# A change to a kernel

A Trainium2 kernel in raw Bass. Each change is traced through the code before it is run; then its result is given, and at the end why.

## The inputs

From the reference program:

~~~python
kernel_name = 'mk_early_fusion_d1_tok_img1024_r4_4797b3'
~~~

The reference program's inputs, by name, type and shape:

~~~text
x: float32 [16, 3, 96, 96]
txt: float32 [16, 128, 256]
L0_tok_W_lin: float32 [256, 768]
L0_tok_b_lin: float32 [256]
L0_tok_class_token: float32 [1, 1, 256]
L0_tok_position_embeddings: float32 [1, 37, 256]
L0_attn_Wq: float32 [256, 256]
L0_attn_Wk: float32 [256, 64]
L0_attn_Wv: float32 [256, 64]
L0_attn_Wo: float32 [256, 256]
L0_ffn_w1: float32 [1024, 256]
L0_ffn_conv_w: float32 [1024, 1, 3]
L0_ffn_conv_b: float32 [1024]
L0_ffn_w2: float32 [256, 1024]
~~~

## The kernel

This version passes the check below. Parts that the changes do not touch are left out, as marked.

~~~python
import numpy as np
from contextlib import ExitStack
import concourse.bass as bass
from concourse import mybir
F32 = mybir.dt.float32
BF16 = mybir.dt.bfloat16
F32R = mybir.dt.float32r
U16 = mybir.dt.uint16
I8 = mybir.dt.int8
ALU = mybir.AluOpType
ACT = mybir.ActivationFunctionType
AX = mybir.AxisListType
B = 16
CH, IMG, PATCH = 3, 96, 16
# ... lines 15 to 17 left out
SEQ = 1 + NPATCH + TXT
D = 256
HQ, HKV, HD = 16, 4, 16
REP = HQ // HKV
HALF_WINDOW = 32
HID = 1024
LN_EPS = 1e-5
QMAX = 127.0
CLIP_MIN = 1e-5
MAGIC = 12582912.0
NEG = -1e30
PAIRS = B // 2
T = 2 * SEQ
NT = 3
TT = T // NT
KD = D // 128
MH = HID // 128
QB = 30
NB = T // QB
QP = REP * QB
KW = QB + 2 * HALF_WINDOW
# ... lines 39 to 41 left out
VS = 2 * HD
QK = HKV * HD
# ... lines 44 to 50 stand in the diff
NPIX = B * GRID * IMG
FIRST_B = 4
FIRST_PIX = FIRST_B * GRID * IMG
FIRST_HALF = 128 * PATCH + HALFP
NTOK = B * NPATCH
TOKT = -(-NTOK // 128)
LAST_TOK = NTOK - 128 * (TOKT - 1)
# ... lines 58 to 60 left out
def tok_pieces(s):
    out = []
    for b in range(B):
        lo, hi = max(NPATCH * b, 128 * s), min(NPATCH * (b + 1), 128 * (s + 1))
        if lo < hi:
            t, row = ((0, 1), (1, SEQ - TT + 1))[b % 2]
            out.append((lo - 128 * s, hi - lo, b // 2, t, row + lo - NPATCH * b))
    return out
def tok_tiles(n):
    return [s for s in range(TOKT) if any(p[2] == n for p in tok_pieces(s))]
C_ID = 0
C_REST = 128
C_ROPE = C_REST
C_KVM = C_ROPE + NT * 2 * HD
C_MAGIC = C_KVM + HKV
C_HOT = C_MAGIC + 1
C_END = C_HOT + 128 + NPATCH
V_PARTS = [(j, t) for j in range(NB) for t in range(NT)
# ... lines 79 to 84 stand in the diff
TURN_K = (-7, -3)
SCORES = tuple(Q * j for j in range(NB))
SHIFT = tuple(Q * j + 4 for j in range(NB))
TURN_P = tuple(Q * j + 6 for j in range(NB))
CONTEXT = tuple(Q * j + 8 for j in range(NB))
CTX_END = [CONTEXT[js[-1]] for js in GROUPS]
TURN_CTX = tuple(q + 3 for q in CTX_END)
SELECT = tuple(q + 7 for q in CTX_END)
# ... lines 93 to 101 stand in the diff
KEEP_K = (-6, -2)
EXP = tuple(Q * j + 4 for j in range(NB))
# ... lines 104 to 114 stand in the diff
ADD_ATT = tuple(q + 12 for q in CTX_END)
VAR2 = (61,)
# ... lines 117 to 139 stand in the diff
    c = np.zeros((128, C_END), np.float32)
    c[:, C_ID:C_ID + 128] = np.eye(128, dtype=np.float32)
    for kv in range(HKV):
        for part in range(2):
            c[QK * part + HD * kv:QK * part + HD * (kv + 1), C_KVM + kv] = 1.0
    c[:, C_MAGIC] = MAGIC
    at = np.arange(C_END - C_HOT)
    c[at % NPATCH, C_HOT + at] = 1.0
# ... lines 148 to 165 left out
def build(nc, x, txt, w_lin, b_lin, cls, pos, wq, wk, wv, wo, w1, conv_w, conv_b, w2, consts, maskbits, out):
    with ExitStack() as ctx:
        def sb(name, shape, dt=F32):
            return ctx.enter_context(nc.sbuf_tensor(name, shape, dt))
        def sem(name):
            return ctx.enter_context(nc.semaphore(name))
        def sems(name, n):
            return [sem(f"{name}{k}") for k in range(n)]
        def carve(region, offset, rows, shape, dt=F32):
            size = int(np.prod(shape))
            cols = {F32: size, BF16: size // 2, I8: size // 4}[dt]
            view = region[0:rows, offset:offset + cols]
            if dt != F32:
                view = view.bitcast(dt)
            names = "abcd"[:len(shape)]
            if len(shape) > 1:
                view = view.rearrange(f"p ({' '.join(names)}) -> p {' '.join(names)}", **dict(zip(names, shape)))
            return view, offset + cols
        cst = sb("cst", [128, C_END])
        ident = cst[:, C_ID:C_ID + 128]
        rope_tab = cst[0:TT, C_ROPE:C_KVM].rearrange("p (t s h) -> p t s h", t=NT, s=2)
        kvmask = cst[:, C_KVM:C_KVM + HKV]
        magic = cst[:, C_MAGIC:C_MAGIC + 1]
# ... lines 189 to 192 left out
        ones = sb("ones", [128, 128])
        half_neg = sb("half_neg", [TT, NT])
        wqk = sb("wqk", [128, KD, QKC + QK])
        wo_sb = sb("wo_sb", [128, 2, D])
        cw = sb("cw", [128, MH, 3])
        cb = sb("cb", [128, MH])
        w1T = sb("w1T", [128, KD, HID])
        w2T = sb("w2T", [128, MH, D], BF16)
        w1s = sb("w1s", [128, 1])
        w2s = sb("w2s", [128, 1])
        wabs = sb("wabs", [128, 2])
        wstat = sb("wstat", [128, 8])
# ... lines 205 to 212 stand in the diff
        diag, at = carve(shared, at, TT, [T])
        w1n = sb("w1n", [128, MH, D])
        w2n = sb("w2n", [128, 2, HID])
        lin = sb("lin", [128, MH * D])
        wlin, at = carve(lin, 0, 128, [2, CH * PATCH * PATCH])
        w1q, at = carve(lin, 0, 128, [MH, D], BF16)
        w2q, at = carve(lin, at, 128, [2, HID], BF16)
        wlT = sb("wlT", [KROWS, HALFP, D])
        posb = sb("posb", [POSR, D])
        clsb = sb("clsb", [1, 2, D])
        wq_in = sb("wq_in", [128, KD, QC])
        wv_in = sb("wv_in", [128, KD, QK])
        tokp = sb("tokp", [128, 2, D])
# ... lines 226 to 230 left out
        xn = sb("xn", [TT, NT, D])
        xnT = sb("xnT", [128, KD, T])
        qk = sb("qk", [TT, NT, QKC + QK])
# ... lines 234 to 236 left out
        qsp = sb("qsp", [TT, NT, ROW])
        q_hl = [sb(f"q_hl{i}", [128, T, REP]) for i in range(2)]
        kbd = [sb(f"kbd{i}", [128, 2, HKV, T]) for i in range(2)]
        vw = [sb(f"vw{i}", [KW, NB, VS, HKV]) for i in range(2)]
        mx = sb("mx", [QP, 4, HKV])
        pr = sb("pr", [QP, 3, HKV * KW])
# ... lines 243 to 251 left out
        am1 = sb("am1", [TT, 4, NT])
        xT_hi = sb("xT_hi", [128, KD, T])
        xT_lo = sb("xT_lo", [128, KD, T])
        am2 = sb("am2", [TT, 4, NT])
# ... lines 256 to 261 stand in the diff
        img_in, img_rest = sems("img_in", CH), sems("img_rest", CH)
        txt_first, txt_rest = sem("txt_first"), sem("txt_rest")
        tok_in = sems("tok_in", TOKT)
        cls_made, cls_moved = sem("cls_made"), sem("cls_moved")
        zeroed, v_ones = sem("zeroed"), sem("v_ones")
        identb_made, neg_made = sem("identb_made"), sem("neg_made")
        wl_turned, wl_kept, wl_kept2 = sem("wl_turned"), sem("wl_kept"), sem("wl_kept2")
        wq_ordered = sem("wq_ordered")
        tok_summed, tok_kept = sem("tok_summed"), sem("tok_kept")
        w_absed, w_sumall, w_ternary, w_turned, w_kept = (sem(s) for s in (
            "w_absed", "w_sumall", "w_ternary", "w_turned", "w_kept"))
        setup_chain = sem("setup_chain")
        stats1, aggr1, var1, rstd1, xn_made = (sem(s) for s in ("stats1", "aggr1", "var1", "rstd1", "xn_made"))
        xn_turned, xn_kept = sem("xn_turned"), sem("xn_kept")
        qk_done, qk_kept = sem("qk_done"), sem("qk_kept")
        rope_parts, roped, q_high, q_split = sems("rope_parts", NT), sems("roped", NT), sems("q_high", NT), sems("q_split", NT)
        q_turned, q_kept, k_turned, k_kept = sem("q_turned"), sem("q_kept"), sem("k_turned"), sem("k_kept")
        v_in = sems("v_in", 2)
        scored, maxed, shifted, exped = sem("scored"), sem("maxed"), sem("shifted"), sem("exped")
        p_turned, p_kept, ctx_done = sem("p_turned"), sem("p_kept"), sem("ctx_done")
        ctx_kept, ctx_turned, sums_inv, ctx_normed = (sem(s) for s in (
            "ctx_kept", "ctx_turned", "sums_inv", "ctx_normed"))
        ctx_picked, sel_kept, wo_done, h1_made = sem("ctx_picked"), sem("sel_kept"), sem("wo_done"), sem("h1_made")
        stats2, aggr2, var2, rstd2, xn2_made = (sem(s) for s in ("stats2", "aggr2", "var2", "rstd2", "xn2_made"))
        max1, clip1, scale1, undo1, x_rounded, xs_made = (sem(s) for s in (
            "max1", "clip1", "scale1", "undo1", "x_rounded", "xs_made"))
# ... lines 288 to 295 stand in the diff
        out_v = out.rearrange("(n b) s d -> n (b s) d", b=2).rearrange("n (t p) d -> n p t d", t=NT)
        txt_v = txt.rearrange("(n b) s d -> b s n d", b=2)
# ... lines 298 to 310 left out
        def wait_inputs(eng, n):
# ... lines 312 to 314 left out
            eng.wait_ge(cls_made, 1)
            eng.wait_ge(cls_moved, 16)
            for s in tok_tiles(n):
                eng.wait_ge(tok_in[s], 16 * len(tok_pieces(s)))
        block = ctx.enter_context(nc.Block())
        @block.sync
        def _(sp):
# ... lines 322 to 372 left out
            sp.wait_ge(stored, 16 * PAIRS)
        @block.gpsimd
        def _(pool):
# ... lines 376 to 381 left out
            nc.gpsimd.memset(ones[:, :], 1.0).then_inc(v_ones, 1)
# ... lines 383 to 386 left out
            def norm1(n):
# ... lines 388 to 391 left out
                for t in range(NT):
                    o = nc.gpsimd.tensor_scalar(xn[:, t, :], h[:, n, t, :], mv1[:, t, 0:1], rs1[:, t:t + 1],
                                                ALU.subtract, ALU.mult)
                o.then_inc(xn_made, 1)
            def rope(n, t):
                heads = HQ + HKV
# ... lines 398 to 405 stand in the diff
                nc.gpsimd.tensor_tensor(rsn[:, :].rearrange("p (h d) -> p h d", h=heads), q_v,
                                        rope_tab[:, t, 1, :].unsqueeze(1).to_broadcast([TT, heads, HD]),
                                        ALU.mult).then_inc(rope_parts[t], 1)
                pool.wait_ge(rope_parts[t], n + 1)
                for e in range(2):
                    o = nc.gpsimd.tensor_tensor(qkr[:, e::2], rc[:, e::2], rsn[:, 1 - e::2], ALU.add)
                o.then_inc(roped[t], 1)
                pool.wait_ge(roped[t], n + 1)
                if n:
                    pool.wait_ge(q_turned if t < NT - 1 else k_turned, NT * n if t < NT - 1 else 2 * n)
                    if t < NT - 1:
                        pool.wait_ge(k_turned, 2 * n)
                r_v = qkr[:, :].rearrange("p (g c) -> p g c", c=QK)
                s_v = qsp[:, t, 0:2 * QKC].rearrange("p (g a c) -> p g a c", a=2, c=QK)
                nc.gpsimd.tensor_scalar(s_v[:, :, 0, :].bitcast(F32R), r_v, 1.0, 1.0, ALU.mult, ALU.mult)
                nc.gpsimd.tensor_scalar(qsp[:, t, 2 * QKC:].bitcast(F32R), qkr[:, QC:], 1.0, 1.0,
                                        ALU.mult, ALU.mult).then_inc(q_high[t], 1)
                pool.wait_ge(q_high[t], n + 1)
                nc.gpsimd.tensor_tensor(s_v[:, :, 1, :].bitcast(F32R), r_v, s_v[:, :, 0, :],
                                        ALU.subtract).then_inc(q_split[t], 1)
            def norm2(n):
# ... lines 427 to 429 left out
                pool.wait_ge(rstd2, n + 1)
                for t in range(NT):
# ... lines 432 to 453 stand in the diff
            lin_v = w_lin.rearrange("(t p) f -> t p f", p=128)
            for t in range(2):
                act.dma_start(wlin[:, t, :], lin_v[t]).then_inc(wlin_in, 16)
            act.dma_start(clsb[:, 0, :], cls[0, :, :]).then_inc(cls_in, 16)
            act.dma_start(clsb[:, 1, :], pos[0, 0:1, :]).then_inc(cls_in, 16)
            act.dma_start(posb[0:NPATCH, :], pos[0, 1:, :]).then_inc(pos_in, 16)
            act.dma_start(posb[NPATCH:POSR, :], b_lin.unsqueeze(0)).then_inc(pos_in, 16)
# ... lines 461 to 464 left out
            act.dma_start(wqk[:, :, QC:QKC], wk.rearrange("(k p) n -> p k n", p=128)).then_inc(wqk_in, 16)
            act.dma_start(wv_in[:, :, :], wv.rearrange("(k p) n -> p k n", p=128)).then_inc(wqk_in, 16)
            act.dma_start(mask_sb[:, :], maskbits).then_inc(mask_in, 16)
            wo_v = wo.rearrange("(v c e h) d -> e c v h d", v=HKV, c=2, e=2)
            for e in range(2):
                for c in range(2):
                    for kv in range(HKV):
                        r0 = QK * e + HD * kv
                        act.dma_start(wo_sb[r0:r0 + HD, c, :], wo_v[e, c, kv]).then_inc(wts_in, 16)
            for s in range(2):
# ... lines 475 to 510 stand in the diff
                g = NB * n + j
                act.wait_ge(shifted, g + 1)
                if g >= 3:
                    act.wait_ge(p_turned, g - 2)
                nc.scalar.activation(pr[:, g % 3, :], S_BANKS[g % 2][0:QP, 0:HKV * KW], ACT.Exp,
                                     scale=HD ** -0.5).then_inc(exped, 1)
            def keep_p(n, j):
# ... lines 518 to 521 left out
                nc.scalar.copy(pT[:, g % 3, :], PT_BANK[0:KW, 0:HKV * QP]).then_inc(p_kept, 1)
            def keep_ctx(n, k):
# ... lines 524 to 527 left out
                nc.scalar.copy(ctxT[:, 0:len(js) * QP], C_BANK[:, 0:len(js) * QP]).then_inc(ctx_kept, 1)
            def keep_sel(n, k):
                js = GROUPS[k]
                act.wait_ge(ctx_picked, NG * n + k + 1)
                if n and k == 0:
# ... lines 533 to 544 stand in the diff
                    act.wait_ge(up_done, MH * n)
                for k in range(KD):
                    o = nc.scalar.copy(xT_hi[:, k, :].bitcast(F32R), Z_BANKS[k][:, 0:T])
                o.then_inc(x_high, 1)
# ... lines 549 to 568 stand in the diff
                if s < 2:
                    nc.scalar.copy(w1T[:, s, :].bitcast(F32R), src).then_inc(w_kept, 1)
                else:
                    nc.scalar.copy(w2T[:, :, (s - 2) * 128:(s - 1) * 128],
                                   src.rearrange("p (m d) -> p m d", m=MH)).then_inc(w_kept, 1)
            for q in range(FIRST, LAST):
# ... lines 575 to 586 left out
                for n, _ in due(q, HIGH_X):
                    high_x(n)
                for n, m in due(q, MID):
                    mid(n, m)
# ... lines 591 to 606 stand in the diff
            def link(o):
                link_count[0] += 1
                o.then_inc(setup_chain, 1)
                dve.wait_ge(setup_chain, link_count[0])
            dve.wait_ge(ident_in, 16)
# ... lines 612 to 648 stand in the diff
                    dve.wait_ge(xn_made, n)
                for t in range(NT):
# ... lines 651 to 653 left out
                for t in range(NT):
                    o = nc.vector.bn_aggr(mv1[:, t, :], st1[:, t, :])
# ... lines 656 to 661 stand in the diff
                if g >= 4:
                    dve.wait_ge(shifted, g - 3)
                nc.vector.tensor_reduce(mx[:, g % 4, :].bitcast(F32R),
                                        S_BANKS[g % 2][0:QP, 0:HKV * KW].rearrange("p (k c) -> p k c", k=HKV),
                                        axis=AX.X, op=ALU.max).then_inc(maxed, 1)
            def norm(n, k):
# ... lines 668 to 670 left out
                nc.vector.reciprocal(rcp[:, 0:cnt * HKV], src[:, :, HD]).then_inc(sums_inv, 1)
                dve.wait_ge(sums_inv, NG * n + k + 1)
                nc.vector.tensor_tensor(ctxn[:, 0:cnt, :].rearrange("p c (v d) -> p (c v) d", d=HD), src[:, :, 0:HD],
                                        rcp[:, 0:cnt * HKV].unsqueeze(2).to_broadcast([QP, cnt * HKV, HD]),
                                        ALU.mult).then_inc(ctx_normed, 1)
            def add_att(n, t):
                dve.wait_ge(wo_done, NT * n + t + 1)
                nc.vector.tensor_tensor(h[:, n, t, :], N_BANK[0:TT, 0:D], h[:, n, t, :], ALU.add).then_inc(h1_made, 1)
                dve.wait_ge(h1_made, NT * n + t + 1)
                nc.vector.bn_stats(st2[:, t, :], h[:, n, t, :]).then_inc(stats2, 1)
            def var_2(n):
# ... lines 682 to 688 left out
                nc.vector.tensor_scalar(ve2[:, :], mv2[:, :, 1], LN_EPS, None, ALU.add).then_inc(var2, 1)
            def max_x(n):
                dve.wait_ge(xn2_made, n + 1)
                if n:
                    dve.wait_ge(x_rounded, n)
                    dve.wait_ge(xs_made, n)
                nc.vector.tensor_reduce(am1[:, 0, :], xn2[:, :, :], axis=AX.X, op=ALU.max,
                                        apply_absolute_value=True).then_inc(max1, 1)
                dve.wait_ge(max1, n + 1)
                nc.vector.tensor_scalar(am1[:, 1, :], am1[:, 0, :], CLIP_MIN, 1.0 / QMAX, ALU.max, ALU.mult).then_inc(clip1, 1)
                dve.wait_ge(clip1, n + 1)
                nc.vector.reciprocal(am1[:, 2, :], am1[:, 1, :]).then_inc(scale1, 1)
                nc.vector.tensor_scalar(am1[:, 3, :], am1[:, 1, :], w1s[0:TT, 0:1], None, ALU.mult).then_inc(undo1, 1)
            def low_x(n):
                dve.wait_ge(x_high, n + 1)
                if n:
                    dve.wait_ge(up_done, MH * n)
                for k in range(KD):
                    o = nc.vector.tensor_tensor(xT_lo[:, k, :].bitcast(F32R), Z_BANKS[k][:, 0:T], xT_hi[:, k, :],
                                                ALU.subtract)
                o.then_inc(x_low, 1)
            def taps(n, m):
                z_v = Z_BANKS[m % 2][:, 0:T].rearrange("p (b s) -> p b s", b=2)
                u_v = u[:, m, :].rearrange("p (b s) -> p b s", b=2)
                dve.wait_ge(mid_tap, MH * n + m + 1)
                nc.vector.scalar_tensor_tensor(out=u_v[:, :, 1:SEQ], in0=z_v[:, :, 0:S1], scalar=cw[:, m, 0:1],
                                               in1=u_v[:, :, 1:SEQ], op0=ALU.mult, op1=ALU.add).then_inc(left_tap, 1)
# ... lines 716 to 734 stand in the diff
                    dve.wait_ge(ffn_added, NT * n)
                nc.vector.tensor_reduce(am2[:, 0, :], Z_BANKS[0][0:TT, 0:NT * 128].rearrange("p (t c) -> p t c", t=NT),
                                        axis=AX.X, op=ALU.max).then_inc(max2, 1)
                dve.wait_ge(max2, n + 1)
                nc.vector.tensor_scalar(am2[:, 1, :], am2[:, 0, :], 2 * CLIP_MIN, 1.0 / QMAX, ALU.max, ALU.mult).then_inc(clip2, 1)
                dve.wait_ge(clip2, n + 1)
                nc.vector.reciprocal(am2[:, 2, :], am2[:, 1, :]).then_inc(scale2, 1)
                nc.vector.tensor_scalar(am2[:, 3, :], am2[:, 1, :], w2s[0:TT, 0:1], None, ALU.mult).then_inc(undo2, 1)
                dve.wait_ge(scale2, n + 1)
                if n:
                    dve.wait_ge(scale_spread, n)
                for t in range(NT):
# ... lines 747 to 759 stand in the diff
                if t == 0:
                    dve.wait_ge(undo2, n + 1)
                nc.vector.scalar_tensor_tensor(out=h[:, n, t, :], in0=Z_BANKS[t % 2][0:TT, 0:D], scalar=am2[:, 3, t:t + 1],
                                               in1=h[:, n, t, :], op0=ALU.mult, op1=ALU.add).then_inc(ffn_added, 1)
            for q in range(FIRST, LAST):
# ... lines 765 to 767 left out
                    norm(n, k)
                for n, t in due(q, ADD_ATT):
# ... lines 770 to 775 stand in the diff
                    max_x(n)
                for n, _ in due(q, LOW_X):
# ... lines 778 to 800 stand in the diff
            pe.wait_ge(wlin_in, 32)
            for s in range(4):
                dt, px0 = s // 2, 4 * (s % 2)
                for n in range(4):
                    o = nc.tensor.transpose(WL_BANKS[s][0:KROWS, n * 128:(n + 1) * 128], wlin[:, dt, px0 + n::HALFP], ident)
                o.then_inc(wl_turned, 1)
            def patch(s):
                rows = 128 if s < TOKT - 1 else LAST_TOK
                if s >= 2:
                    pe.wait_ge(tok_kept, s - 1)
                if s == TOKT - 1:
                    pe.wait_ge(w_kept, 1)
                dst = Z_BANKS[s % 2][0:rows, 0:D]
                for px in range(HALFP):
                    at = HALFP + px + s * 128 * PATCH
                    nc.tensor.matmul(dst, img[:, at:at + PATCH * (rows - 1) + 1:PATCH], wlT[:, px, :],
                                     start=(px == 0), stop=False)
                shift = C_HOT + 128 * s % NPATCH
                nc.tensor.matmul(dst, cst[0:POSR, shift:shift + rows], posb[:, :],
                                 start=False, stop=True).then_inc(tok_summed, 1)
# ... lines 821 to 826 left out
            patch(0)
            pe.wait_ge(wq_ordered, 1)
            def sum_weights():
                pe.wait_ge(w_absed, 2)
                pe.wait_ge(v_ones, 1)
                nc.tensor.matmul(PT_BANK[:, 0:2], ones[:, :], wabs[:, :], start=True, stop=True).then_inc(w_sumall, 1)
            def turn_ternary(s):
                pe.wait_ge(identb_made, 1)
                pe.wait_ge(w_ternary, 1 if s < 2 else 2)
                if s >= 2:
                    pe.wait_ge(w_kept, s - 1)
                pe.wait_ge(tok_kept, min(TOKT, s + 3))
                dst = Z_BANKS[s % 2][:, :].bitcast(BF16)
                for m in range(MH):
                    src = w1q[:, m, s * 128:(s + 1) * 128] if s < 2 else w2q[:, s - 2, m * 128:(m + 1) * 128]
                    o = nc.tensor.transpose(dst[:, m * 128:(m + 1) * 128], src, identb[:, :])
                o.then_inc(w_turned, 1)
            def turn_xn(n, k):
                if k == 0:
# ... lines 846 to 884 stand in the diff
                if j == 0:
                    pe.wait_ge(k_kept, 2 * (n + 1))
# ... lines 887 to 951 left out
            def turn_xs(n):
# ... lines 953 to 955 left out
                else:
                    pe.wait_ge(w_kept, 4)
                    pe.wait_ge(tok_kept, TOKT)
# ... lines 959 to 963 left out
            def up(n, m):
                if m < 2:
                    pe.wait_ge(x_low, n + 1)
                else:
                    pe.wait_ge(conv_done, MH * n + m - 1)
                dst = Z_BANKS[m % 2][:, 0:T]
# ... lines 970 to 973 left out
                o.then_inc(up_done, 1)
# ... lines 975 to 987 stand in the diff
                    o = nc.tensor.matmul(Z_BANKS[t % 2][0:TT, 0:D], gq[:, m, t * TT:(t + 1) * TT], w2T[:, m, :],
                                         start=(m == 0), stop=(m == MH - 1))
                o.then_inc(down_done, 1)
# ... lines 991 to 1052 left out
~~~

## The check

Each version is built for the chip and then run in the instruction-level simulator with its race detector on. The run must end, and the outputs must be finite and agree with the reference within bounds. A version can fail by a data race, a semaphore race, a deadlock, NaN or inf, wrong values, a read of memory that it has not written, or a refusal by the build. The simulator fills memory that was never written with NaN and refuses most reads of bytes that still belong to an earlier tile. The race detector takes semaphore waits and drains, with what follows from them, as order. Queue order serves between TensorE's matmuls and transposes, except in the row-tile case below; on another engine it does not order a compute instruction's write after an earlier compute instruction's read, whatever the distance. It also counts as data races, when nothing orders them, two engines on one PSUM bank and 32-partition quadrant, reads included; two matmuls from different row tiles of one tiling mode into one bank and quadrant; and two Pool instructions in which different Q7 cores both read or both write the same 16 partitions, the cores being counted from each operand's start partition. A wait on an engine's compute instruction covers its earlier compute instructions. Most reads of SBUF or PSUM bytes last written under another tensor's name are refused, padding included.

## Change 1, to the kernel above

~~~diff
--- before.py
+++ after.py
@@ -44,7 +44,6 @@
 QC = REP * QK
 QKC = QC + QK
 ROW = 2 * QKC + QK
-HALFC = MH // 2
 S1 = SEQ - 1
 KROWS = 2 * CH * PATCH
 HALFP = PATCH // 2
@@ -79,6 +78,7 @@
            if key_start(j) < TT * (t + 1) and key_start(j) + KW > TT * t]
 Q = 4
 STEP = Q * NB
+NP = MH // 2
 TURN_XN = (-43, -41)
 PROJECT = (-39, -35, -31)
 TURN_Q = (-27, -19, -11)
@@ -93,9 +93,9 @@
 OUT_PROJ = tuple(q + 11 for q in CTX_END)
 TURN_XS = (74,)
 UP = tuple(80 + 2 * m for m in range(MH))
-TURN_MAX = (104,)
-SPREAD = (106,)
-DOWN = (112, 114, 116)
+TURN_MAX = (107,)
+SPREAD = (109,)
+DOWN = (114, 116, 117)
 KEEP_XN = (-42, -40)
 KEEP_QK = (-38, -34, -30)
 KEEP_Q = (-26, -18, -10)
@@ -104,11 +104,9 @@
 KEEP_P = tuple(Q * j + 6 for j in range(NB))
 KEEP_CTX = tuple(q + 1 for q in CTX_END)
 KEEP_SEL = tuple(q + 8 for q in CTX_END)
-QUANT_X = (68,)
 HIGH_X = (75,)
 MID = tuple(81 + 2 * m for m in range(MH))
-TANH = (90, 97)
-CONV_G = (109, 110)
+TANH = tuple(86 + 4 * p for p in range(NP))
 STATS1 = (-52,)
 MAX_S = tuple(Q * j + 1 for j in range(NB))
 NORM = tuple(q + 4 for q in CTX_END)
@@ -117,23 +115,25 @@
 MAX_X = (66,)
 LOW_X = (76,)
 TAPS = tuple(82 + 2 * m for m in range(MH))
-SILU = (92, 98)
-SCALE2 = (105,)
-QUANT_G = (107, 108)
-ADD_FFN = (113, 115, 117)
+SILU = tuple(88 + 4 * p for p in range(NP))
+MAX_G = tuple(90 + 4 * p for p in range(NP))
+SCALE2 = (108,)
+QUANT_G = (110, 111, 112, 113)
+ADD_FFN = (115, 117, 118)
 NORM1 = (-47,)
 ROPE = (-37, -30, -22)
 NORM2 = (62,)
-DEQUANT_X = (69,)
+QUANT_X = (69,)
+CONV_G = (111, 112, 113, 114)
 LOAD_V = (-33,)
-STORE = (118,)
+STORE = (119,)
 FIRST, LAST = -52, (PAIRS - 1) * STEP + 120
-PATCHES = (-30, 0, 12, 24)
-KEEP_PATCH = (-29, 1, 13, 25)
-ABS_W, TERNARY = (-26, -22), (-14, -6)
-SUM_W = -20
-TURN_W = (2, 14, 26, 34)
-KEEP_W = (3, 15, 27, 35)
+PATCHES = (-29, 3, 11, 19)
+KEEP_PATCH = tuple(q + 1 for q in PATCHES)
+ABS_W, SUM_W = (4, 8), 15
+TERNARY = (18, 22, 26, 30, 34, 38)
+TURN_W = (31, 33, 43, 45)
+KEEP_W = (33, 35, 45, 47)
 def due(q, times):
     return [(n, k) for n in range(PAIRS) for k, t in enumerate(times) if t + STEP * n == q]
 def constants():
@@ -205,8 +205,8 @@
         shared = sb("shared", [128, NPIX + HALFP])
         img = shared[0:KROWS, :]
         u, at = carve(shared, 0, 128, [MH, T])
-        th, at = carve(shared, at, 128, [HALFC, T])
-        gm, at = carve(shared, at, 128, [3, T])
+        th, at = carve(shared, at, 128, [2, 2, T])
+        gm, at = carve(shared, at, 128, [NP + 1, T])
         g8, at = carve(shared, at, 128, [MH, T], I8)
         gq, at = carve(shared, at, 128, [MH, T], BF16)
         xn2, at = carve(shared, at, TT, [NT, D])
@@ -256,6 +256,14 @@
         banks = [ctx.enter_context(nc.psum_tensor(f"bank{k}", [128, 512], F32)) for k in range(8)]
         S_BANKS, PT_BANK, C_BANK, N_BANK, F_BANK, Z_BANKS = banks[0:2], *banks[2:6], banks[6:8]
         WL_BANKS = [*S_BANKS, PT_BANK, C_BANK]
+        def xn_bank(n, k):
+            return F_BANK if n else (F_BANK, C_BANK)[k]
+        def qk_bank(n, t):
+            return F_BANK if n else (N_BANK, PT_BANK, S_BANKS[0])[t]
+        def q_bank(n, t):
+            return F_BANK if n else (S_BANKS[1], F_BANK, C_BANK)[t]
+        def k_bank(n, part):
+            return F_BANK if n else (N_BANK, PT_BANK)[part]
         ident_in, wlin_in, consts_in, pos_in, cls_in, wqk_in = (sem(s) for s in (
             "ident_in", "wlin_in", "consts_in", "pos_in", "cls_in", "wqk_in"))
         wts_in, w12_in, mask_in = sem("wts_in"), sem("w12_in"), sem("mask_in")
@@ -288,8 +296,8 @@
         xs_turned, x_high, x_low = sem("xs_turned"), sem("x_high"), sem("x_low")
         up_done, mid_tap, left_tap, conv_done, tanhed, silued = (sem(s) for s in (
             "up_done", "mid_tap", "left_tap", "conv_done", "tanhed", "silued"))
-        half_maxed, g_maxed, max_turned, max2, clip2, scale2, undo2, diag_made = (sem(s) for s in (
-            "half_maxed", "g_maxed", "max_turned", "max2", "clip2", "scale2", "undo2", "diag_made"))
+        piece_maxed, g_maxed, max_turned, max2, clip2, scale2, undo2, diag_made = (sem(s) for s in (
+            "piece_maxed", "g_maxed", "max_turned", "max2", "clip2", "scale2", "undo2", "diag_made"))
         scale_spread, g_scaled, g_kept, down_done, ffn_added = (sem(s) for s in (
             "scale_spread", "g_scaled", "g_kept", "down_done", "ffn_added"))
         stored = sem("stored")
@@ -398,8 +406,10 @@
                 pool.wait_ge(qk_kept, NT * n + t + 1)
                 if t:
                     pool.wait_ge(q_split[t - 1], n + 1)
+                elif n > 1:
+                    pool.wait_ge(q_split[NT - 1], n)
                 elif n:
-                    pool.wait_ge(q_split[NT - 1], n)
+                    pool.wait_ge(q_split[0], 1)
                 q_v = qk[:, t, 0:QKC].rearrange("p (h d) -> p h d", h=heads)
                 nc.gpsimd.tensor_tensor(rc[:, :].rearrange("p (h d) -> p h d", h=heads), q_v,
                                         rope_tab[:, t, 0, :].unsqueeze(1).to_broadcast([TT, heads, HD]), ALU.mult)
@@ -432,22 +442,36 @@
                     o = nc.gpsimd.tensor_scalar(xn2[:, t, :], h[:, n, t, :], mv2[:, t, 0:1], rs2[:, t:t + 1],
                                                 ALU.subtract, ALU.mult)
                 o.then_inc(xn2_made, 1)
-            def dequant_x(n):
+            def quant_x(n):
+                pool.wait_ge(scale1, n + 1)
+                for t in range(NT):
+                    o = nc.gpsimd.tensor_scalar(xn2[:, t, :], xn2[:, t, :], am1[:, 2, t:t + 1], MAGIC,
+                                                ALU.mult, ALU.add)
+                o.then_inc(x_rounded, 1)
+                pool.wait_ge(undo1, n + 1)
                 pool.wait_ge(x_rounded, n + 1)
-                pool.wait_ge(undo1, n + 1)
                 for t in range(NT):
                     o = nc.gpsimd.tensor_scalar(xn2[:, t, :], xn2[:, t, :], MAGIC, am1[:, 3, t:t + 1],
                                                 ALU.subtract, ALU.mult)
                 o.then_inc(xs_made, 1)
+            def conv_g(n, p):
+                ms = slice(2 * p, 2 * p + 2)
+                pool.wait_ge(g_scaled, NP * n + p + 1)
+                if n:
+                    pool.wait_ge(down_done, NT * n)
+                nc.gpsimd.tensor_copy(gq[:, ms, :], g8[:, ms, :]).then_inc(g_kept, 1)
             for q in range(FIRST, LAST):
                 for n, _ in due(q, NORM1):
                     norm1(n)
                 for n, _ in due(q, NORM2):
                     norm2(n)
-                for n, _ in due(q, DEQUANT_X):
-                    dequant_x(n)
+                for n, _ in due(q, QUANT_X):
+                    quant_x(n)
+                for n, p in due(q, CONV_G):
+                    conv_g(n, p)
                 for n, t in due(q, ROPE):
-                    rope(n, t)
+                    if n or t == 0:
+                        rope(n, t)
         @block.scalar
         def _(act):
             act.dma_start(cst[:, 0:C_REST], consts[:, 0:C_REST]).then_inc(ident_in, 16)
@@ -475,36 +499,43 @@
                 act.wait_ge(wl_turned, 2 * s + 1)
                 nc.scalar.copy(wlT[:, 4 * 0:4, s * 128:(s + 1) * 128],
                                WL_BANKS[2 * s][0:KROWS, :].rearrange("p (x d) -> p x d", x=4)).then_inc(wl_kept, 1)
+            def keep_patch(s):
+                rows = 128 if s < TOKT - 1 else LAST_TOK
+                act.wait_ge(tok_summed, s + 1)
+                if s >= 2:
+                    act.wait_ge(tok_in[s - 2], 16 * len(tok_pieces(s - 2)))
+                nc.scalar.copy(tokp[0:rows, s % 2, :], Z_BANKS[s % 2][0:rows, 0:D]).then_inc(tok_kept, 1)
             act.wait_ge(wqk_in, 16 * 3)
             for k in range(KD):
                 nc.scalar.copy(wqk[:, k, 0:QC].rearrange("p (r v h) -> p v r h", r=REP, v=HKV),
                                wq_in[:, k, :].rearrange("p (v r h) -> p v r h", r=REP, v=HKV))
             nc.scalar.copy(wqk[:, :, QKC:].rearrange("p k (h v) -> p k h v", v=HKV),
                            wv_in[:, :, :].rearrange("p k (v h) -> p k h v", v=HKV)).then_inc(wq_ordered, 1)
+            keep_patch(0)
             act.wait_ge(consts_in, 16)
             def keep_xn(n, k):
                 act.wait_ge(xn_turned, KD * n + k + 1)
                 if n:
                     act.wait_ge(qk_done, NT * n)
-                nc.scalar.copy(xnT[:, k, :], F_BANK[:, 0:T]).then_inc(xn_kept, 1)
+                nc.scalar.copy(xnT[:, k, :], xn_bank(n, k)[:, 0:T]).then_inc(xn_kept, 1)
             def keep_qk(n, t):
                 act.wait_ge(qk_done, NT * n + t + 1)
                 if n:
                     act.wait_ge(rope_parts[t], n)
                     act.wait_ge(v_in[(n - 1) % 2], 16 * len(V_PARTS) * ((n - 1) // 2 + 1))
-                nc.scalar.copy(qk[:, t, :], F_BANK[0:TT, 0:QKC + QK]).then_inc(qk_kept, 1)
+                nc.scalar.copy(qk[:, t, :], qk_bank(n, t)[0:TT, 0:QKC + QK]).then_inc(qk_kept, 1)
             def keep_q(n, t):
                 act.wait_ge(q_turned, NT * n + t + 1)
                 if n >= 2:
                     act.wait_ge(scored, NB * (n - 1))
                 nc.scalar.copy(q_hl[n % 2][:, t * TT:(t + 1) * TT, :].bitcast(F32R),
-                               F_BANK[:, 0:REP * TT].rearrange("p (r c) -> p c r", r=REP)).then_inc(q_kept, 1)
+                               q_bank(n, t)[:, 0:REP * TT].rearrange("p (r c) -> p c r", r=REP)).then_inc(q_kept, 1)
             def keep_k(n, part):
                 act.wait_ge(k_turned, 2 * n + part + 1)
                 if n >= 2:
                     act.wait_ge(scored, NB * (n - 1))
                 for kv in range(HKV):
-                    o = nc.scalar.activation(kbd[n % 2][:, part, kv, :].bitcast(F32R), F_BANK[:, 0:T], ACT.Copy,
+                    o = nc.scalar.activation(kbd[n % 2][:, part, kv, :].bitcast(F32R), k_bank(n, part)[:, 0:T], ACT.Copy,
                                              scale=kvmask[:, kv:kv + 1])
                 o.then_inc(k_kept, 1)
             def exp(n, j):
@@ -533,12 +564,6 @@
                     act.wait_ge(wo_done, NT * n)
                 nc.scalar.copy(ctxP[:, :, js[0] * QB:(js[-1] + 1) * QB],
                                N_BANK[:, 0:len(js) * QP // 2].rearrange("p (q c) -> p c q", c=2)).then_inc(sel_kept, 1)
-            def quant_x(n):
-                act.wait_ge(scale1, n + 1)
-                for t in range(NT):
-                    o = nc.scalar.activation(xn2[:, t, :], xn2[:, t, :], ACT.Identity, bias=magic[0:TT, :],
-                                             scale=am1[:, 2, t:t + 1])
-                o.then_inc(x_rounded, 1)
             def high_x(n):
                 act.wait_ge(xs_turned, n + 1)
                 if n:
@@ -549,20 +574,15 @@
             def mid(n, m):
                 act.wait_ge(up_done, MH * n + m + 1)
                 if n:
-                    act.wait_ge(g_scaled, 2 * (n - 1) + m // HALFC + 1)
+                    act.wait_ge(g_scaled, NP * (n - 1) + m // 2 + 1)
                 nc.scalar.activation(u[:, m, :], Z_BANKS[m % 2][:, 0:T], ACT.Identity, bias=cb[:, m:m + 1],
                                      scale=cw[:, m, 1:2]).then_inc(mid_tap, 1)
-            def tanh(n, c):
-                act.wait_ge(conv_done, MH * n + HALFC * (c + 1))
-                if n or c:
-                    act.wait_ge(silued, 2 * n + c)
-                nc.scalar.activation(th[:, :, :], u[:, HALFC * c:HALFC * (c + 1), :], ACT.Tanh,
+            def tanh(n, p):
+                act.wait_ge(conv_done, MH * n + 2 * p + 2)
+                if n or p >= 2:
+                    act.wait_ge(silued, NP * n + p - 1)
+                nc.scalar.activation(th[:, p % 2, :, :], u[:, 2 * p:2 * p + 2, :], ACT.Tanh,
                                      scale=0.5).then_inc(tanhed, 1)
-            def conv_g(n, c):
-                act.wait_ge(g_scaled, 2 * n + c + 1)
-                if n:
-                    act.wait_ge(down_done, NT * n)
-                nc.scalar.copy(gq[:, HALFC * c:HALFC * (c + 1), :], g8[:, HALFC * c:HALFC * (c + 1), :]).then_inc(g_kept, 1)
             def keep_ternary(s):
                 act.wait_ge(w_turned, s + 1)
                 src = Z_BANKS[s % 2][:, :].bitcast(BF16)
@@ -591,16 +611,16 @@
                 for n, j in due(q, KEEP_P):
                     keep_p(n, j)
                 for n, part in due(q, KEEP_K):
-                    keep_k(n, part)
-                for n, _ in due(q, QUANT_X):
-                    quant_x(n)
-                for n, c in due(q, TANH):
-                    tanh(n, c)
-                for n, c in due(q, CONV_G):
-                    conv_g(n, c)
+                    if n or part == 0:
+                        keep_k(n, part)
+                for n, p in due(q, TANH):
+                    tanh(n, p)
                 for s, t in enumerate(KEEP_W):
                     if t == q:
                         keep_ternary(s)
+                for s, t in enumerate(KEEP_PATCH):
+                    if t == q:
+                        keep_patch(s + 1)
         @block.vector
         def _(dve):
             link_count = [0]
@@ -612,37 +632,33 @@
             nc.vector.tensor_copy(identb[:, :], ident).then_inc(identb_made, 1)
             nc.vector.tensor_scalar(neg_id[:, :].bitcast(F32R), ident[0:QP, 0:QP], -1.0, None,
                                     ALU.mult).then_inc(neg_made, 1)
-            dve.wait_ge(cls_in, 32)
-            nc.vector.tensor_tensor(h[0:1, :, 0, :], clsb[:, 0:1, :].to_broadcast([1, PAIRS, D]),
-                                    clsb[:, 1:2, :].to_broadcast([1, PAIRS, D]), ALU.add).then_inc(cls_made, 1)
             for s in range(2):
                 dve.wait_ge(wl_turned, 2 * s + 2)
                 nc.vector.tensor_copy(wlT[:, 4:8, s * 128:(s + 1) * 128],
                                       WL_BANKS[2 * s + 1][0:KROWS, :].rearrange("p (x d) -> p x d", x=4)).then_inc(wl_kept2, 1)
-            def keep_patch(s):
-                rows = 128 if s < TOKT - 1 else LAST_TOK
-                dve.wait_ge(tok_summed, s + 1)
-                if s >= 2:
-                    dve.wait_ge(tok_in[s - 2], 16 * len(tok_pieces(s - 2)))
-                nc.vector.tensor_copy(tokp[0:rows, s % 2, :], Z_BANKS[s % 2][0:rows, 0:D]).then_inc(tok_kept, 1)
-            keep_patch(0)
+            dve.wait_ge(cls_in, 32)
+            nc.vector.tensor_tensor(h[0:1, :, 0, :], clsb[:, 0:1, :].to_broadcast([1, PAIRS, D]),
+                                    clsb[:, 1:2, :].to_broadcast([1, PAIRS, D]), ALU.add).then_inc(cls_made, 1)
             def abs_w(n):
                 dve.wait_ge(w12_in, 32)
                 w = (w1n, w2n)[n]
                 nc.vector.tensor_reduce(wabs[:, n:n + 1], w[:, :, :], axis=AX.XY, op=ALU.add,
                                         apply_absolute_value=True).then_inc(w_absed, 1)
-            def ternary(n):
-                if n == 0:
+            def ternary(n, part):
+                w, tern = ((w1n, w1q), (w2n, w2q))[n]
+                if n == 0 and part == 0:
                     dve.wait_ge(w_sumall, 1)
                     link(nc.vector.tensor_scalar(wstat[:, 0:2], PT_BANK[:, 0:2], 1.0 / (HID * D), CLIP_MIN,
                                                  ALU.mult, ALU.max))
                     nc.vector.tensor_scalar(w1s[:, :], wstat[:, 0:1], 1.0, None, ALU.mult)
                     nc.vector.tensor_scalar(w2s[:, :], wstat[:, 1:2], 0.5, None, ALU.mult)
                     link(nc.vector.reciprocal(wstat[:, 2:4], wstat[:, 0:2]))
-                w, tern = ((w1n, w1q), (w2n, w2q))[n]
-                link(nc.vector.tensor_scalar(w[:, :, :], w[:, :, :], wstat[:, 2 + n:3 + n], MAGIC, ALU.mult, ALU.add))
-                link(nc.vector.tensor_scalar(w[:, :, :], w[:, :, :], MAGIC, 1.0, ALU.subtract, ALU.min))
-                nc.vector.tensor_scalar(tern[:, :, :], w[:, :, :], -1.0, None, ALU.max).then_inc(w_ternary, 1)
+                if part == 0:
+                    link(nc.vector.tensor_scalar(w[:, :, :], w[:, :, :], wstat[:, 2 + n:3 + n], MAGIC, ALU.mult, ALU.add))
+                elif part == 1:
+                    link(nc.vector.tensor_scalar(w[:, :, :], w[:, :, :], MAGIC, 1.0, ALU.subtract, ALU.min))
+                else:
+                    nc.vector.tensor_scalar(tern[:, :, :], w[:, :, :], -1.0, None, ALU.max).then_inc(w_ternary, 1)
             def stats1_of(n):
                 wait_inputs(dve, n)
                 if n:
@@ -656,6 +672,36 @@
                 o.then_inc(aggr1, 1)
                 dve.wait_ge(aggr1, n + 1)
                 nc.vector.tensor_scalar(ve1[:, :], mv1[:, :, 1], LN_EPS, None, ALU.add).then_inc(var1, 1)
+            def rope_first(t):
+                heads = HQ + HKV
+                rot, swap, both = pr[0:TT, 0, 0:QKC], pr[0:TT, 1, 0:QKC], pr[0:TT, 2, 0:QKC]
+                dve.wait_ge(qk_kept, t + 1)
+                if t == 2:
+                    dve.wait_ge(q_split[1], 1)
+                q_v = qk[:, t, 0:QKC].rearrange("p (h d) -> p h d", h=heads)
+                nc.vector.tensor_tensor(rot.rearrange("p (h d) -> p h d", h=heads), q_v,
+                                        rope_tab[:, t, 0, :].unsqueeze(1).to_broadcast([TT, heads, HD]), ALU.mult)
+                nc.vector.tensor_tensor(swap.rearrange("p (h d) -> p h d", h=heads), q_v,
+                                        rope_tab[:, t, 1, :].unsqueeze(1).to_broadcast([TT, heads, HD]),
+                                        ALU.mult).then_inc(rope_parts[t], 1)
+                dve.wait_ge(rope_parts[t], 1)
+                for e in range(2):
+                    o = nc.vector.tensor_tensor(both[:, e::2], rot[:, e::2], swap[:, 1 - e::2], ALU.add)
+                o.then_inc(roped[t], 1)
+                dve.wait_ge(roped[t], 1)
+                r_v = both.rearrange("p (g c) -> p g c", c=QK)
+                s_v = qsp[:, t, 0:2 * QKC].rearrange("p (g a c) -> p g a c", a=2, c=QK)
+                nc.vector.tensor_copy(s_v[:, :, 0, :].bitcast(F32R), r_v)
+                nc.vector.tensor_copy(qsp[:, t, 2 * QKC:].bitcast(F32R), both[:, QC:]).then_inc(q_high[t], 1)
+                dve.wait_ge(q_high[t], 1)
+                nc.vector.tensor_tensor(s_v[:, :, 1, :].bitcast(F32R), r_v, s_v[:, :, 0, :],
+                                        ALU.subtract).then_inc(q_split[t], 1)
+            def keep_k_first():
+                dve.wait_ge(k_turned, 2)
+                for kv in range(HKV):
+                    o = nc.vector.tensor_scalar(kbd[0][:, 1, kv, :].bitcast(F32R), k_bank(0, 1)[:, 0:T],
+                                                kvmask[:, kv:kv + 1], None, ALU.mult)
+                o.then_inc(k_kept, 1)
             def max_s(n, j):
                 g = NB * n + j
                 dve.wait_ge(scored, g + 1)
@@ -716,19 +762,21 @@
                 dve.wait_ge(left_tap, MH * n + m + 1)
                 nc.vector.scalar_tensor_tensor(out=u_v[:, :, 0:S1], in0=z_v[:, :, 1:SEQ], scalar=cw[:, m, 2:3],
                                                in1=u_v[:, :, 0:S1], op0=ALU.mult, op1=ALU.add).then_inc(conv_done, 1)
-            def silu(n, c):
-                ms = slice(HALFC * c, HALFC * (c + 1))
-                dve.wait_ge(tanhed, 2 * n + c + 1)
-                nc.vector.scalar_tensor_tensor(out=u[:, ms, :], in0=th[:, :, :], scalar=1.0, in1=u[:, ms, :],
+            def silu(n, p):
+                ms = slice(2 * p, 2 * p + 2)
+                dve.wait_ge(tanhed, NP * n + p + 1)
+                nc.vector.scalar_tensor_tensor(out=u[:, ms, :], in0=th[:, p % 2, :, :], scalar=1.0, in1=u[:, ms, :],
                                                op0=ALU.add, op1=ALU.mult).then_inc(silued, 1)
-                dve.wait_ge(silued, 2 * n + c + 1)
-                if n and c == 0:
+            def max_g(n, p):
+                dve.wait_ge(silued, NP * n + p + 1)
+                if n and p == 0:
                     dve.wait_ge(max_turned, n)
-                nc.vector.tensor_reduce(gm[:, c, :], u[:, ms, :].rearrange("p m t -> p t m"), axis=AX.X, op=ALU.max,
-                                        apply_absolute_value=True).then_inc(half_maxed, 1)
-                if c:
-                    dve.wait_ge(half_maxed, 2 * n + 2)
-                    nc.vector.tensor_tensor(gm[:, 2, :], gm[:, 0, :], gm[:, 1, :], ALU.max).then_inc(g_maxed, 1)
+                nc.vector.tensor_reduce(gm[:, p, :], u[:, 2 * p:2 * p + 2, :].rearrange("p m t -> p t m"), axis=AX.X,
+                                        op=ALU.max, apply_absolute_value=True).then_inc(piece_maxed, 1)
+                if p == NP - 1:
+                    dve.wait_ge(piece_maxed, NP * (n + 1))
+                    nc.vector.tensor_reduce(gm[:, NP, :], gm[:, 0:NP, :].rearrange("p m t -> p t m"), axis=AX.X,
+                                            op=ALU.max).then_inc(g_maxed, 1)
             def scale_2(n):
                 dve.wait_ge(max_turned, n + 1)
                 if n:
@@ -747,13 +795,13 @@
                     o = nc.vector.tensor_scalar(diag[:, t * TT:(t + 1) * TT], ident[0:TT, 0:TT], am2[:, 2, t:t + 1],
                                                 None, ALU.mult)
                 o.then_inc(diag_made, 1)
-            def quant_g(n, c):
-                ms = slice(HALFC * c, HALFC * (c + 1))
+            def quant_g(n, p):
+                ms = slice(2 * p, 2 * p + 2)
                 dve.wait_ge(scale_spread, n + 1)
                 if n:
-                    dve.wait_ge(g_kept, 2 * (n - 1) + c + 1)
+                    dve.wait_ge(g_kept, NP * (n - 1) + p + 1)
                 nc.vector.tensor_tensor(g8[:, ms, :], u[:, ms, :],
-                                        Z_BANKS[1][:, 0:T].unsqueeze(1).to_broadcast([128, HALFC, T]),
+                                        Z_BANKS[1][:, 0:T].unsqueeze(1).to_broadcast([128, 2, T]),
                                         ALU.mult).then_inc(g_scaled, 1)
             def add_ffn(n, t):
                 dve.wait_ge(down_done, NT * n + t + 1)
@@ -770,6 +818,12 @@
                     add_att(n, t)
                 for n, _ in due(q, STATS1):
                     stats1_of(n)
+                for n, t in due(q, ROPE):
+                    if n == 0 and t:
+                        rope_first(t)
+                for n, part in due(q, KEEP_K):
+                    if n == 0 and part:
+                        keep_k_first()
                 for n, _ in due(q, VAR2):
                     var_2(n)
                 for n, _ in due(q, MAX_X):
@@ -778,23 +832,22 @@
                     low_x(n)
                 for n, m in due(q, TAPS):
                     taps(n, m)
-                for n, c in due(q, SILU):
-                    silu(n, c)
+                for n, p in due(q, SILU):
+                    silu(n, p)
+                for n, p in due(q, MAX_G):
+                    max_g(n, p)
                 for n, _ in due(q, SCALE2):
                     scale_2(n)
-                for n, c in due(q, QUANT_G):
-                    quant_g(n, c)
+                for n, p in due(q, QUANT_G):
+                    quant_g(n, p)
                 for n, t in due(q, ADD_FFN):
                     add_ffn(n, t)
-                for s, t in enumerate(KEEP_PATCH):
-                    if t == q:
-                        keep_patch(s + 1)
                 for n, t in enumerate(ABS_W):
                     if t == q:
                         abs_w(n)
-                for n, t in enumerate(TERNARY):
+                for s, t in enumerate(TERNARY):
                     if t == q:
-                        ternary(n)
+                        ternary(s // 3, s % 3)
         @block.tensor
         def _(pe):
             pe.wait_ge(ident_in, 16)
@@ -846,39 +899,42 @@
                     pe.wait_ge(xn_made, n + 1)
                     if n:
                         pe.wait_ge(k_kept, 2 * n)
-                else:
+                elif n:
                     pe.wait_ge(xn_kept, KD * n + k)
                 for t in range(NT):
-                    o = nc.tensor.transpose(F_BANK[:, t * TT:(t + 1) * TT], xn[:, t, k * 128:(k + 1) * 128],
+                    o = nc.tensor.transpose(xn_bank(n, k)[:, t * TT:(t + 1) * TT], xn[:, t, k * 128:(k + 1) * 128],
                                             ident[0:TT, 0:TT])
                 o.then_inc(xn_turned, 1)
             def project(n, t):
                 if t == 0:
                     pe.wait_ge(xn_kept, KD * (n + 1))
-                else:
+                elif n:
                     pe.wait_ge(qk_kept, NT * n + t)
                 for k in range(KD):
-                    o = nc.tensor.matmul(F_BANK[0:TT, 0:QKC + QK], xnT[:, k, t * TT:(t + 1) * TT], wqk[:, k, :],
+                    o = nc.tensor.matmul(qk_bank(n, t)[0:TT, 0:QKC + QK], xnT[:, k, t * TT:(t + 1) * TT], wqk[:, k, :],
                                          start=(k == 0), stop=(k == KD - 1))
                 o.then_inc(qk_done, 1)
             def turn_q(n, t):
                 pe.wait_ge(q_split[t], n + 1)
                 if t == 0:
                     pe.wait_ge(qk_kept, NT * (n + 1))
-                else:
+                elif n:
                     pe.wait_ge(q_kept, NT * n + t)
                 for r in range(REP):
-                    o = nc.tensor.transpose(F_BANK[:, r * TT:(r + 1) * TT], qsp[:, t, 2 * QK * r:2 * QK * (r + 1)],
+                    o = nc.tensor.transpose(q_bank(n, t)[:, r * TT:(r + 1) * TT], qsp[:, t, 2 * QK * r:2 * QK * (r + 1)],
                                             ident[0:TT, 0:TT])
                 o.then_inc(q_turned, 1)
             def turn_k(n, part):
-                if part == 0:
+                if n == 0:
+                    for t in range(NT):
+                        pe.wait_ge(q_split[t], 1)
+                elif part == 0:
                     pe.wait_ge(q_kept, NT * (n + 1))
                 else:
                     pe.wait_ge(k_kept, 2 * n + part)
                 at = 2 * QC + QK * part
                 for t in range(NT):
-                    o = nc.tensor.transpose(F_BANK[:, t * TT:(t + 1) * TT], qsp[:, t, at:at + 2 * QK], ident[0:TT, 0:TT])
+                    o = nc.tensor.transpose(k_bank(n, part)[:, t * TT:(t + 1) * TT], qsp[:, t, at:at + 2 * QK], ident[0:TT, 0:TT])
                 o.then_inc(k_turned, 1)
             def scores(n, j):
                 g = NB * n + j
@@ -975,13 +1031,13 @@
             def turn_max(n):
                 pe.wait_ge(g_maxed, n + 1)
                 for t in range(NT):
-                    o = nc.tensor.transpose(Z_BANKS[0][0:TT, t * 128:(t + 1) * 128], gm[:, 2, t * TT:(t + 1) * TT], ident)
+                    o = nc.tensor.transpose(Z_BANKS[0][0:TT, t * 128:(t + 1) * 128], gm[:, NP, t * TT:(t + 1) * TT], ident)
                 o.then_inc(max_turned, 1)
             def spread(n):
                 pe.wait_ge(diag_made, n + 1)
                 nc.tensor.matmul(Z_BANKS[1][:, 0:T], ones[0:TT, :], diag, start=True, stop=True).then_inc(scale_spread, 1)
             def down(n, t):
-                pe.wait_ge(g_kept, 2 * (n + 1))
+                pe.wait_ge(g_kept, NP * (n + 1))
                 if t == 2:
                     pe.wait_ge(ffn_added, NT * n + 1)
                 for m in range(MH):
~~~

### Trace

**1. Inventory of the diff, in order.**
- Constants: `HALFC` is replaced by `NP = MH // 2` = 4. The FFN slots move, and TANH, SILU and MAX_G run in four pieces. QUANT_X and CONV_G become Pool slots.
- Weight slots: PATCHES is (-29,3,11,19), ABS_W (4,8), SUM_W 15, TERNARY 18..38, TURN_W (31,33,43,45), KEEP_W (33,35,45,47).
- Buffers: `th` becomes [2,2,T] and `gm` becomes [NP+1,T].
- Banks: pair 0 gets its own banks through `xn_bank`, `qk_bank`, `q_bank` and `k_bank`.
- Semaphores: `half_maxed` becomes `piece_maxed`.
- Pool: the rope wait changes, and `quant_x` and `conv_g` are added. For n=0 only rope t=0 stays.
- ACT: gains `keep_patch`, loses `quant_x` and `conv_g`, and tanh works in pieces.
- DVE: gains `rope_first`, `keep_k_first` and `max_g`, splits `ternary`, and loses `keep_patch`.
- PE: bank helpers, dropped n=0 waits, `gm[:, NP]`, and the wait `NP*(n+1)`.

**2. Sizes.**
IMG 96 and PATCH 16 give 36 patches per image. NTOK is 576, TOKT 5, LAST_TOK 64. The four PATCHES slots hold patch(1)..patch(4), since ACT calls `keep_patch(s + 1)`. `th` grows from 4 to 4 blocks of T, so not at all. `gm` grows from 3T to 5T inside `shared`, which has NPIX + HALFP = 16·6·96 + 8 = 9224 words. NPATCH 36 and TXT are partly unseen, so the total is not formed.

**3. Pair 0's banks.**
- turn_xn(0,0) uses F and turn_xn(0,1) uses C. Does dropping the `xn_kept` wait matter? The banks differ, and project(0,0) waits `xn_kept` 2.
- project(0,·) uses N, PT and S0. turn_q(0,0) waits `qk_kept` 3. Its target S1 had no reader since wlT, and the wl waits before patch(0) are left out.
- turn_q(0,1) uses F, last read by keep_xn(0,0), which `xn_kept` 2 covers. turn_q(0,2) uses C, covered the same way.
- turn_k(0,·) uses N and PT, last read by keep_qk, covered by `qk_kept` 3.
- scores(0,0) waits `k_kept` 2, one increment from ACT keep_k(0,0) and one from DVE `keep_k_first`. Both are needed, and ACT's covers its keep_q copies. These banks are ordered.

**4. `rope_first`.**
It uses `pr` slots 0 to 2 as scratch. Could exp(0,0) overwrite `pr` too early? exp waits `shifted` 1, which follows `maxed` 1 from DVE, later in the same queue than the waited `q_split[2]` work. Between t=1 and t=2, `dve.wait_ge(q_split[1], 1)` orders reuse. `rope_tab` is reached after `qk_kept`, which ACT raises after `consts_in`. Operands are SBUF float32, the `qsp` outputs bitcast to `F32R`, on DVE, which is legal.

For n=1, Pool waits `q_split[0]` 1, its own earlier rope. `qk_kept` 5 rests on keep_qk(1,1), which waits `rope_parts[1]` 1, so DVE's and Pool's increments do not mix.

**5. Pool `quant_x` and `conv_g`.**
The second `quant_x` pass waits `x_rounded`. `conv_g` waits `g_scaled` 4n+p+1. quant_g(n,p) waits `g_kept` 4(n-1)+p+1, which is that piece's previous conversion. silu reuses `th[p % 2]`, and tanh p waits `silued` 4n+p-1, which is piece p-2. These close.

**6. SUM_W = 15 and PT_BANK.**
`sum_weights` is unchanged: `pe.wait_ge(w_absed, 2)`, `pe.wait_ge(v_ones, 1)`, then a matmul into `PT_BANK[:, 0:2]`. At the old slot -20 no softmax transposes had begun. At 15, TURN_P = 6+4j puts turn_p(0..2) at 6, 10 and 14. KEEP_P puts keep_p(2) at 14 on ACT, which reads `PT_BANK[0:KW, 0:HKV * QP]`.

Does anything on PE order that read before slot 15?
- `w_absed` 2 comes from DVE slot 8, which knows nothing of keep_p(2).
- `v_ones` comes from Pool at setup.
- context(2), which would need `p_kept` 3, is at slot 16.
- scores and shift fall at 12 and 16, and patch(3) at 11.
- TURN_CTX, SELECT and OUT_PROJ hang on CTX_END. A turn_ctx at 15 would need keep_ctx at slot 13, before keep_p(2).
- Pair 1's PE slots are -43+STEP and so on. Those waits name `xn_made`, `q_split[t]`, `qk_kept`, `q_kept`, `xn_kept` and `k_kept`. Could `qk_kept` cover it? STEP depends on the left-out TXT. DOWN ending at 117 and TURN_XS at 74+STEP suggest STEP 44, with project(1,2) at 13 and turn_q(1,0) at 17. Neither reaches ACT's slot 14 before slot 15.

In the other direction, keep_p(2) waits on turn_p(2), which covers PE only up to slot 14. The write and the read are therefore unordered on the same bank and quadrants. The Trainium skill's PSUM page says TensorE writing against ScalarE reading one bank and quadrant collides even at different columns. Here columns 0 and 1 overlap as well.

**7. The sum's reader.**
ternary(0,0) on DVE at 18 reads `PT_BANK[:, 0:2]`. turn_p(3) is at 18 on PE. Its chain is exp(3), `shifted`, and `maxed` from DVE slot 13, which precedes the ternary read. No printed line orders that read before turn_p(3)'s write. The body of turn_p is left out, but an unchanged wait written for the old slots is not evidence of this order. A second conflict is likely.

**8. patch(4).**
It still has `if s == TOKT - 1: pe.wait_ge(w_kept, 1)`, now at slot 19. Only `keep_ternary` raises `w_kept`. On ACT, keep_patch(4) at 20 waits `tok_summed` 5, raised by patch(4). keep_ternary(0) sits at 33 in the same ACT queue. So patch(4) waits for ACT slot 33 while ACT slot 20 waits for patch(4). This is a certain cycle. The old slots had KEEP_W 3 before PATCHES 24.

**9. Is slot 15 reached first?**
Of `tok_kept`, patch(1), patch(2) and patch(3) at -29, 3 and 11 need 1 and 2 at most. Pairs 0 and 1 need tiles 0 and 1, both kept early. Nothing printed blocks PE or ACT before slot 15, so both racing accesses execute before PE stands at slot 19.

**10. Weighing.**
There are at least two faults: an unordered PE write against an ACT read of PT_BANK around slots 14 and 15, and a wait cycle at slots 19 and 20. The race holds on every schedule and its accesses run earlier. The forecast is a data race, with the hang next if the detector let it through.

Verdict before the run: it fails with a data race (chance of passing: 2 in 100).

### Result

The version failed with a data race.

~~~text
PsumBankConflict: PSUM bank conflict (core 0): Activation READ(bank2) and the earlier PE WRITE(bank2) both use PSUM bank 2, partitions 0-31, and nothing orders them: the earlier instruction is PE instruction #130 and engine Activation is only synchronized with PE instructions through #129.
Prior Instruction I-3854 :  PE Matmult wait:S[v_ones]>=1 out=[dt.float32@bank2_set:[[512, 128], [1, 2]]] in=[dt.float32@wabs_set:[[2, 128], [1, 2]], dt.float32@ones_set:[[128, 128], [1, 128]]] start_tensor_calc=True stop_tensor_calc=True tile_size=(128, 128) tile_position=(0, 0)  update:S[w_sumall]++1
Current Instruction I-1011 : ACT TensorCopy wait:S[p_turned]>=3 out=[dt.float32@pT_set+960:[[1440, 94], [1, 480]]] in=[dt.float32@bank2_set:[[512, 94], [1, 480]]]  update:S[p_kept]++1
~~~

## Trying a fix

Step 6 found it: bank2 is `PT_BANK`, PE #130 the `w_sumall` matmul, I-1011 `keep_p(2)`. Step 7's reader and step 8's cycle follow. `Z_BANKS[1]` is free after `tok_kept` 4 until `w_ternary` 1; turn_ternary(0) must await `tok_kept` 5, since patch(4) now precedes it.

~~~diff
--- before.py
+++ after.py
@@ -649,5 +649,5 @@
                 if n == 0 and part == 0:
                     dve.wait_ge(w_sumall, 1)
-                    link(nc.vector.tensor_scalar(wstat[:, 0:2], PT_BANK[:, 0:2], 1.0 / (HID * D), CLIP_MIN,
+                    link(nc.vector.tensor_scalar(wstat[:, 0:2], Z_BANKS[1][:, 0:2], 1.0 / (HID * D), CLIP_MIN,
                                                  ALU.mult, ALU.max))
                     nc.vector.tensor_scalar(w1s[:, :], wstat[:, 0:1], 1.0, None, ALU.mult)
@@ -862,6 +862,4 @@
                 if s >= 2:
                     pe.wait_ge(tok_kept, s - 1)
-                if s == TOKT - 1:
-                    pe.wait_ge(w_kept, 1)
                 dst = Z_BANKS[s % 2][0:rows, 0:D]
                 for px in range(HALFP):
@@ -883,5 +881,6 @@
                 pe.wait_ge(w_absed, 2)
                 pe.wait_ge(v_ones, 1)
-                nc.tensor.matmul(PT_BANK[:, 0:2], ones[:, :], wabs[:, :], start=True, stop=True).then_inc(w_sumall, 1)
+                pe.wait_ge(tok_kept, TOKT - 1)
+                nc.tensor.matmul(Z_BANKS[1][:, 0:2], ones[:, :], wabs[:, :], start=True, stop=True).then_inc(w_sumall, 1)
             def turn_ternary(s):
                 pe.wait_ge(identb_made, 1)
@@ -889,5 +888,5 @@
                 if s >= 2:
                     pe.wait_ge(w_kept, s - 1)
-                pe.wait_ge(tok_kept, min(TOKT, s + 3))
+                pe.wait_ge(tok_kept, TOKT)
                 dst = Z_BANKS[s % 2][:, :].bitcast(BF16)
                 for m in range(MH):
~~~

The sum at 15 follows `keep_patch(3)` at 12, and the next writer of `Z_BANKS[1]`, turn_ternary(1) at 33, waits for `w_ternary` 1, raised after DVE's read. patch(4) at 19 uses the other bank, whose reader `tok_kept` 3 covers, so its `w_kept` wait can go. The new waits name ACT slots 12 and 20, before PE slots 15 and 31. What remains is a fault in left-out bodies or in later FFN slots; a pass is likely. Chance of passing: 82 in 100.

The patched version passed the check.

The run confirms that the patched version as a whole passes; it was not run on a chip, and no hunk was tested alone. The patch cures the race and the wait cycle, and keeps the new slots. The sum at slot 15 now also waits for `keep_patch(3)` at 12. "must await `tok_kept` 5" is too strong: a softmax wait on ACT after slot 20 likely orders `turn_ternary(0)` already, though those bodies are left out.

## Why change 1 failed

The deciding rule is in the check and the Trainium skill's PSUM page: TensorE and ScalarE may not use one bank and quadrant at once. Before the change the sum came at -20, ahead of softmax, and its DVE read at -14 preceded `maxed`, on which `turn_p` depends. A chip is exposed too: a collision if they overlap in time, and, from the code, two overwritten probability columns if the sum lands before the copy.

The trace in hindsight. The forecast was right, and steps 6 and 9 decided it. Step 6 took the wait of `keep_p(2)` on `turn_p(2)` as given, though the body of `keep_p` is left out; the message shows it as `p_turned` >= 3. The STEP of 44 in step 6 and the claim on S1 in step 3 rest on guesses or left-out lines.

Step 7's read by `ternary(0,0)` against `turn_p(3)` is likely but was not reached by a run; the patched version lacks it, since the sum left the bank. Step 8's cycle follows from the printed lines, but no run showed it; the patched version drops that wait, which had guarded `Z_BANKS[0]` when `keep_ternary(0)` came before `patch(4)`.

To carry over. When a setup step is moved to a later slot of a software pipeline, list who uses its PSUM bank around the new slot and check that waits, direct or through other engines, order the step after the previous reader, and the next writer after the reader of the step's result. Check too that no wait it or its neighbours carry is now raised only behind work that itself waits for that step, as in step 8's cycle.
